# A change to a kernel

A Trainium2 kernel in raw Bass. Each change is traced through the code before it is run; then its result is given, and at the end why.

## The inputs

From the reference program:

~~~python
kernel_name = 'mk_vit_tower_postln_d1_tok_img1024_r4_6b3ebd'
~~~

The reference program's inputs, by name, type and shape:

~~~text
x: float32 [16, 3, 96, 96]
L0_tok_W_lin: float32 [256, 768]
L0_tok_b_lin: float32 [256]
L0_tok_class_token: float32 [1, 1, 256]
L0_tok_position_embeddings: float32 [1, 37, 256]
L0_attn_Wq: float32 [256, 1024]
L0_attn_Wk: float32 [256, 1024]
L0_attn_Wv: float32 [256, 512]
L0_attn_Wa: float32 [256, 8]
L0_attn_Wb: float32 [256, 8]
L0_attn_Wg: float32 [256, 512]
L0_attn_Wo: float32 [512, 256]
L0_attn_A_log: float32 [8]
L0_attn_dt_bias: float32 [8]
L0_attn_conv_q: float32 [1024, 4]
L0_attn_conv_k: float32 [1024, 4]
L0_attn_conv_v: float32 [512, 4]
L0_attn_o_norm_w: float32 [64]
L0_ffn_weight_q: int8 [256, 256]
L0_ffn_weight_scale: float32 [256]
L0_ffn_bias: float32 [256]
~~~

## The kernel

This version passes the check below. Parts that the changes do not touch are left out, as marked.

~~~python
from contextlib import ExitStack
import numpy as np
import concourse.bass as bass
from concourse import mybir
F32 = mybir.dt.float32
BF16 = mybir.dt.bfloat16
I8 = mybir.dt.int8
I32 = mybir.dt.int32
ALU = mybir.AluOpType
ACT = mybir.ActivationFunctionType
AX = mybir.AxisListType
P = 128
NSEQ, T, TP = 16, 37, 40
SEAT = 64
NCP = NSEQ // 2
ROWS = SEAT + TP
NTOK = NSEQ * T
HSEQ = NSEQ // 2
HTOK = HSEQ * T
D = 256
DC = D // P
NF = 6
NPATCH = T - 1
HPATCH = HSEQ * NPATCH
H, KD, VD = 8, 128, 64
NPAIR = H // 2
KS = 4
BL = 10
NB = TP // BL
CW = NCP * TP
EPS_NORM2 = 1e-12
EPS_RMS = 1e-5
EPS_LN = 1e-5
EPS_Q = 1e-6
MAGIC = 12582912.0
LOWM, LOWU = BL // 2, BL // 2 - 1
LOWN = (LOWM - 1) * LOWU
HIGHN = (BL - LOWM) * (BL - 1)
NR = LOWN + HIGHN
TRI = 2 * BL
QCOL = 488
PARA = 32
XPW = KS - 1 + NSEQ * TP
NC = 5
WARM = 8
NT = 5
TAIL = NTOK - (NT - 1) * P
GROUPS = ((0, 1, 2), (3, 4))
LN_STEPS = tuple(2 * len(g) + 1 for g in GROUPS)
Q_STEPS = tuple(len(g) + 2 for g in GROUPS)
C_ID = 0
C_IDB = C_ID + P
C_ME = C_IDB + CW
C_MD = C_ME + TP
C_LOC = C_MD + TP
C_END = C_LOC + BL
ZEROED = NC + 2 + 4 + 1 + 6
def rows_of(n):
    return P if n < NT - 1 else TAIL
def group_of(n):
    return 0 if n < len(GROUPS[0]) else 1
def vit_layer(nc, xT, wlin, wq, wk, wv, wg, wab, wo, pos, vecs, taps, adt, onw, consts, sels, wffn, fvec, out):
    with ExitStack() as ctx:
        def sb(name, shape, dt=F32):
            return ctx.enter_context(nc.sbuf_tensor(name, shape, dt))
        def bank2(name):
            return ctx.enter_context(nc.psum_tensor(name, [P, 2, 512], F32))
        def sem(name):
            return ctx.enter_context(nc.semaphore(name))
# ... lines 70 to 73 left out
        vec_sb = sb("vec_sb", [P, 2, DC])
        tap_sb = sb("tap_sb", [P, NPAIR * NC * KS])
        wab_sb = sb("wab_sb", [P, DC, 2 * H])
        adt_sb = sb("adt_sb", [PARA + H, 2])
        onw_sb = sb("onw_sb", [P, 1])
        wk_sb = sb("wk_sb", [P, NPAIR, DC, 2 * KD])
        wq_sb = sb("wq_sb", [P, NPAIR, DC, 2 * KD])
        wv_sb = sb("wv_sb", [P, NPAIR, DC, 2 * VD])
        wg_sb = sb("wg_sb", [P, NPAIR, DC, 2 * VD])
        wo_sb = sb("wo_sb", [P, NPAIR, D])
        wf8 = sb("wf8", [P, DC * D // 4], I32)
        wf = sb("wf", [P, DC, D], BF16)
        fv_sb = sb("fv_sb", [P, 2, D])
        idb16 = sb("idb16", [P, P], BF16)
        hT = sb("hT", [P, DC, NTOK])
        clsp = sb("clsp", [P, DC])
        posb = sb("posb", [P, DC, NPATCH])
        ebeta = sb("ebeta", [ROWS, NCP * H])
        ebeta1 = sb("ebeta1", [ROWS, NCP * H])
        rbeta = sb("rbeta", [ROWS, NCP * H])
        beta = sb("beta", [ROWS, NCP, H])
        expA = sb("expA", [PARA + H, 1])
        negA = sb("negA", [PARA + H, 1])
        zabs, zexp, zln, zpos, zsp = [sb(n, [PARA + H, HTOK]) for n in ("zabs", "zexp", "zln", "zpos", "zsp")]
        alpha = sb("alpha", [PARA + H, CW])
        rest = [sb(f"rest{j}", [PARA + H, CW]) for j in range(2)]
        mid = sb("mid", [PARA + H, CW], BF16)
        parts = sb("parts", [ROWS, 2, CW], BF16)
        sel32 = sb("sel32", [ROWS, H * ROWS])
        sel = sb("sel", [ROWS, H * ROWS], BF16)
        xp = [sb(f"xp{c}", [P, XPW]) for c in range(NC)]
        conv = [sb(f"conv{c}", [P, NTOK]) for c in range(NC)]
        KQ = [sb(f"KQ{h}", [P, NSEQ, 2, TP]) for h in range(2)]
        qsq = [sb(f"qsq{h}", [P, NSEQ, TP]) for h in range(2)]
        vT = sb("vT", [P, NSEQ * SEAT])
        gateT = sb("gateT", [P, NPAIR, NTOK])
        dec = [sb(f"dec{h}", [ROWS, CW]) for h in range(2)]
        E = [[sb(f"E{p}{h}", [ROWS, NCP, 2, TP]) for h in range(2)] for p in range(2)]
        Xd = sb("Xd", [ROWS, 2, NCP, TP])
        xg = sb("xg", [ROWS, 2 * NCP, BL])
        xgd = sb("xgd", [ROWS, 2 * NCP, BL])
        xgc = sb("xgc", [ROWS, 2 * NCP, BL])
        n2r = sb("n2r", [ROWS, 2 * NCP])
        n2 = sb("n2", [ROWS, 2 * NCP])
        rk2 = sb("rk2", [ROWS, 2 * NCP])
        cs = sb("cs", [ROWS, 2 * NCP])
        kn = [sb(f"kn{p}", [ROWS, 2 * NCP]) for p in range(2)]
        eq = sb("eq", [ROWS, 2, 2, NCP])
        half_c = sb("half_c", [ROWS, 2 * NCP])
        mhalf_c = sb("mhalf_c", [P, NCP])
        spr = [sb(f"spr{h}", [ROWS, NCP, NR]) for h in range(2)]
        tri = sb("tri", [ROWS, 2, NCP, BL])
        tric = sb("tric", [ROWS, 2, NCP, BL])
        tmp = sb("tmp", [ROWS, 2, NCP, BL])
        T0 = [sb(f"T0{h}", [ROWS, NCP, TP]) for h in range(2)]
        ZP = [sb(f"ZP{h}", [ROWS, NCP, 2 * TP]) for h in range(2)]
        R = sb("R", [ROWS, NCP, 2, VD])
        y = [sb(f"y{h}", [ROWS, NCP, VD]) for h in range(2)]
        osb = [sb(f"osb{h}", [ROWS, NCP, VD]) for h in range(2)]
        osq = [sb(f"osq{h}", [ROWS, NCP, VD]) for h in range(2)]
        osum = [sb(f"osum{h}", [ROWS, NCP]) for h in range(2)]
# ... lines 135 to 137 left out
        OT = sb("OT", [P, NPAIR, NTOK])
        def tiles_in(flat, j=0):
            return flat[:, j * NT * D:(j + 1) * NT * D].rearrange("p (n d) -> p n d", d=D)
# ... lines 141 to 165 left out
        PA, PS, PR, PY = bank2("PA"), bank2("PS"), bank2("PR"), bank2("PY")
        PSN = PS[:, :, :].rearrange("p b n -> p (b n)").rearrange("p (n c) -> p n c", c=P)
        PYN = PY[:, :, :].rearrange("p b n -> p (b n)").rearrange("p (n c) -> p n c", c=P)
        SC = (PSN, PYN)
        PAN = PA[:, :, :].rearrange("p b n -> p (b n)").rearrange("p (n c) -> p n c", c=P)
        PX = [(PR[:, 0, :], PR[:, 1, :], PS[:, 0, :])[n // 2][0:rows_of(n), (n % 2) * D:(n % 2 + 1) * D] for n in range(NT)]
        PF = [(PY[:, 0, :], PY[:, 1, :], PS[:, 1, :])[n // 2][0:rows_of(n), (n % 2) * D:(n % 2 + 1) * D] for n in range(NT)]
        PQT = [PA[:, group_of(n), :].bitcast(BF16)[:, (n % 3) * DC * P:(n % 3 + 1) * DC * P]
               .rearrange("p (c t) -> p c t", c=DC)[:, :, 0:rows_of(n)] for n in range(NT)]
        small_loaded = sem("small_loaded")
        cst_loaded = sem("cst_loaded")
        sel_loaded = sem("sel_loaded")
        wk_loaded = [sem(f"wk_loaded{p}") for p in range(NPAIR)]
        wq_loaded = [sem(f"wq_loaded{p}") for p in range(NPAIR)]
        wv_loaded = [sem(f"wv_loaded{p}") for p in range(NPAIR)]
        wg_loaded = [sem(f"wg_loaded{p}") for p in range(NPAIR)]
        tail_loaded = sem("tail_loaded")
        patch_loaded = [sem(f"patch_loaded{j}") for j in range(NF)]
        late_patch_loaded = [sem(f"late_patch_loaded{j}") for j in range(NF)]
        zeroed = sem("zeroed")
        warm_zeroed = sem("warm_zeroed")
        patch_done = sem("patch_done")
        h_step = sem("h_step")
        beta_done = sem("beta_done")
        alphaz_done = sem("alphaz_done")
        beta_act = sem("beta_act")
        alpha_act = sem("alpha_act")
        alpha_dve = sem("alpha_dve")
        beta_dve = sem("beta_dve")
        parts_step = sem("parts_step")
        proj_done = [sem(f"proj_done{c}") for c in range(NC)]
        xp_copied = [sem(f"xp_copied{c}") for c in range(NC)]
        gate_done = sem("gate_done")
        gate_silu = sem("gate_silu")
        conv0_made = [sem(f"conv0_made{c}") for c in range(NC)]
        conv_tap = [sem(f"conv_tap{c}") for c in range(NC)]
        silu_done = [sem(f"silu_done{c}") for c in range(NC)]
        sq_done = sem("sq_done")
        qnorm_done = sem("qnorm_done")
        eq_made = sem("eq_made")
        vtrans_done = sem("vtrans_done")
        r_made = sem("r_made")
        spread_a_done = sem("spread_a_done")
        decay_scanned = sem("decay_scanned")
        scores_done = sem("scores_done")
        e_made = sem("e_made")
        xd_made = sem("xd_made")
        em_made = sem("em_made")
        blk_step = sem("blk_step")
        kn_made = sem("kn_made")
        xgc_made = sem("xgc_made")
        spread_made = sem("spread_made")
        rep_done = sem("rep_done")
        tri_step = sem("tri_step")
        t0_made = sem("t0_made")
        zp_done = sem("zp_done")
        zp_copied = sem("zp_copied")
        solve_done = sem("solve_done")
        y_made = sem("y_made")
        osb_made = sem("osb_made")
        osq_made = sem("osq_made")
        o_step = sem("o_step")
        onrm_made = sem("onrm_made")
        ogn_made = sem("ogn_made")
        otrans_done = sem("otrans_done")
        ot_made = sem("ot_made")
# ... lines 232 to 255 left out
        def _(sp):
# ... lines 257 to 278 left out
            sp.wait_ge(late_res_made, 2)
            sp.dma_start(out[4 * P:NTOK, :], res[0:TAIL, 4, :]).then_inc(stored, 16)
            sp.wait_ge(stored, 16 * 3)
        @block.gpsimd
        def _(gp):
            for c in range(NC):
                gp.memset(xp[c][:, :], 0.0).then_inc(zeroed, 1)
            gp.memset(alpha[:, :], 0.0).then_inc(zeroed, 1)
            gp.memset(parts[:, :, :], 0.0).then_inc(zeroed, 1)
            for h in range(2):
                gp.memset(KQ[h][:, :, :, T:], 0.0).then_inc(zeroed, 1)
                gp.memset(qsq[h][:, :, T:], 0.0).then_inc(zeroed, 1)
            gp.memset(vT[:, :].rearrange("p (n s) -> p n s", s=SEAT)[:, :, T:], 0.0).then_inc(zeroed, 1)
            gp.memset(half_c[:, :], 0.5).then_inc(zeroed, 1)
            gp.memset(mhalf_c[:, :], -0.5).then_inc(zeroed, 1)
            gp.memset(ones[:, :], 1.0).then_inc(zeroed, 1)
            gp.memset(mv1[:, :, :], 0.0).then_inc(zeroed, 1)
            gp.memset(mv2[:, :, :], 0.0).then_inc(zeroed, 1)
            gp.memset(amax[:, :], 1.0).then_inc(zeroed, 1)
            gp.wait_ge(cst_loaded, 16)
            gp.wait_ge(zeroed, ZEROED)
            def own_block(h, v):
                gp.wait_ge(e_made, 2 * v + h + 1)
                if v > 0:
                    gp.wait_ge(blk_step, 6 * (v - 1) + 1)
                gp.tensor_tensor(Xd[:, h, :, :], E[v % 2][h][:, :, 0, :], mask_d.unsqueeze(1).broadcast_to([ROWS, NCP, TP]),
                                 ALU.mult).then_inc(xd_made, 1)
            def off_diagonal(h, v):
                gp.wait_ge(xd_made, 2 * v + h + 1)
                gp.tensor_tensor(E[v % 2][h][:, :, 0, :], E[v % 2][h][:, :, 0, :], mask_e.unsqueeze(1).broadcast_to([ROWS, NCP, TP]),
                                 ALU.mult).then_inc(em_made, 1)
            def k_norm(v):
                gp.wait_ge(blk_step, 6 * v + 4)
                if v > 1:
                    gp.wait_ge(r_made, 2 * (v - 1))
                gp.tensor_tensor(kn[v % 2][:, :], n2[:, :], half_c[:, :], ALU.pow).then_inc(kn_made, 1)
            def o_scale(h, u):
                gp.wait_ge(o_step, 4 * u + 2 * h + 2)
                gp.tensor_tensor(onrm[h][:, :], omean[h][:, :], mhalf_c[0:ROWS, :], ALU.pow).then_inc(onrm_made, 1)
            def o_normed(h, u):
                gp.wait_ge(onrm_made, 2 * u + h + 1)
                gp.wait_ge(osb_made, 2 * u + h + 1)
                if u > 0:
                    gp.wait_ge(otrans_done, 2 * u)
                gp.tensor_tensor(ogn[:, :, h, :], osb[h][:, :, :], onrm[h][:, :].unsqueeze(2).broadcast_to([ROWS, NCP, VD]),
                                 ALU.mult).then_inc(ogn_made, 1)
            for u in range(-1, NPAIR):
                v = u + 1
                if v < NPAIR:
                    own_block(0, v)
                    own_block(1, v)
                if u > 0:
                    for h in range(2):
                        o_scale(h, u - 1)
                        o_normed(h, u - 1)
                if v < NPAIR:
                    k_norm(v)
                    off_diagonal(0, v)
                    off_diagonal(1, v)
            for h in range(2):
                o_scale(h, NPAIR - 1)
                o_normed(h, NPAIR - 1)
            gp.wait_ge(tail_loaded, 16 * 4)
            def deviation(g, norm):
                step, rs, made = ((ln1_step, rs1, rs1_made), (ln2_step, rs2, rs2_made))[norm]
                t = slice(GROUPS[g][0], GROUPS[g][-1] + 1)
                gp.wait_ge(step[g], LN_STEPS[g])
                gp.tensor_tensor(rs[:, t], ve[:, norm, t], mhalf_c[:, 0:len(GROUPS[g])], ALU.pow).then_inc(made, 1)
            def with_bias(n):
                gp.wait_ge(h1_made, n + 1)
                r = rows_of(n)
                gp.tensor_tensor(h1b[0:r, n, :], h1[0:r, n, :], fv_sb[0:r, 1, :], ALU.add).then_inc(h1b_made, 1)
            def residual(n):
                gp.wait_ge(scaled_made, n + 1)
                gp.wait_ge(h1b_made, n + 1)
                gp.tensor_tensor(x2[:, n, :], f2[:, n, :], h1b[:, n, :], ALU.add).then_inc(x2_made[0], 1)
            deviation(0, 0)
            deviation(1, 0)
            for n in range(NT):
                with_bias(n)
            for n in GROUPS[0]:
                residual(n)
            deviation(0, 1)
            deviation(1, 1)
        @block.scalar
        def _(act):
            act.dma_start(pos_sb[:, :, :], pos).then_inc(small_loaded, 16)
            act.dma_start(vec_sb[:, :, :], vecs).then_inc(small_loaded, 16)
            act.dma_start(wab_sb[:, :, :], wab).then_inc(small_loaded, 16)
            act.dma_start(adt_sb[:, :], adt).then_inc(small_loaded, 16)
            act.dma_start(tap_sb[:, :], taps).then_inc(small_loaded, 16)
            def copy_xp(c, w):
                if w > 0:
                    act.wait_ge(conv_tap[c], 3 * w)
                dst = xp[c][:, KS - 1:XPW].rearrange("p (n t) -> p n t", t=TP)
                for half in range(2):
                    act.wait_ge(proj_done[c], 2 * w + half + 1)
                    act.activation(dst[:, half * HSEQ:(half + 1) * HSEQ, 0:T],
                                   PA[:, half, 0:HTOK].rearrange("p (n t) -> p n t", t=T),
                                   ACT.Copy).then_inc(xp_copied[c], 1)
            def tap0(c, w):
                act.wait_ge(xp_copied[c], 2 * w + 2)
                if w > 0:
                    act.wait_ge(silu_done[c], w)
                j = (w * NC + c) * KS
                act.activation(conv[c][:, :].rearrange("p (n t) -> p n t", t=T),
                               xp[c][:, 0:NSEQ * TP].rearrange("p (n t) -> p n t", t=TP)[:, :, 0:T], ACT.Copy,
                               scale=tap_sb[:, j:j + 1]).then_inc(conv0_made[c], 1)
            def silu(c, w):
                act.wait_ge(conv_tap[c], 3 * w + 3)
                src = conv[c][:, :].rearrange("p (n t) -> p n t", t=T)
                if c < 4:
                    if w > 0:
                        act.wait_ge(scores_done, 2 * (w - 1) + c // 2 + 1)
                    dst = KQ[c // 2][:, :, c % 2, 0:T]
                else:
                    if w > 0:
                        act.wait_ge(vtrans_done, 2 * w)
                    dst = vT[:, :].rearrange("p (n s) -> p n s", s=SEAT)[:, :, 0:T]
                act.activation(dst, src, ACT.Silu).then_inc(silu_done[c], 1)
            def square_q(h, v):
                act.wait_ge(silu_done[2 * h + 1], v + 1)
                if v > 0:
                    act.wait_ge(qnorm_done, 2 * (v - 1) + h + 1)
                act.activation(qsq[h][:, :, 0:T], KQ[h][:, :, 1, 0:T], ACT.Square).then_inc(sq_done, 1)
            def gate(p):
                for half in range(2):
                    act.wait_ge(gate_done, 2 * p + half + 1)
                    act.activation(gateT[:, p, half * HTOK:(half + 1) * HTOK], PA[:, half, 0:HTOK],
                                   ACT.Silu).then_inc(gate_silu, 1)
            def copy_zp(h, half, u):
                act.wait_ge(zp_done, 4 * u + 2 * h + half + 1)
                n = slice(half * NCP // 2, (half + 1) * NCP // 2)
                act.activation(ZP[h][:, n, :], SC[h][0:ROWS, n, 0:2 * TP], ACT.Copy).then_inc(zp_copied, 1)
            def copy_o(h, u):
                act.wait_ge(solve_done, 8 * u + 6 + h + 1)
                if u > 0:
                    act.wait_ge(ogn_made, 2 * (u - 1) + h + 1)
                act.activation(osq[h][:, :, :].rearrange("p n v -> p (n v)"), PY[0:ROWS, h, :], ACT.Square).then_inc(osq_made, 1)
                act.activation(osb[h][:, :, :].rearrange("p n v -> p (n v)"), PY[0:ROWS, h, :], ACT.Copy).then_inc(osb_made, 1)
            def softplus():
                act.wait_ge(alphaz_done, 1)
                act.activation(zabs[:, :], PY[0:PARA + H, 0, 0:HTOK], ACT.Abs, bias=adt_sb[:, 1:2]).then_inc(alpha_act, 1)
                act.wait_ge(alpha_act, 2)
                act.activation(zexp[:, :], zabs[:, :], ACT.Exp, scale=-1.0).then_inc(alpha_act, 1)
                act.wait_ge(alpha_act, 3)
                act.activation(zln[:, :], zexp[:, :], ACT.Ln, bias=1.0).then_inc(alpha_act, 1)
            def exp_alpha():
                act.wait_ge(alpha_dve, 3)
                act.activation(alpha[:, :].rearrange("p (n t) -> p n t", t=TP)[:, :, 1:T],
                               zsp[:, :].rearrange("p (n t) -> p n t", t=T)[:, :, 1:T],
                               ACT.Exp, scale=negA[:, 0:1]).then_inc(alpha_act, 1)
            def exp_beta():
                act.wait_ge(beta_done, 1)
                act.activation(ebeta[:, :], PR[0:ROWS, 0, 0:NCP * H], ACT.Exp, scale=-1.0).then_inc(beta_act, 1)
            act.wait_ge(small_loaded, 16 * 5)
            act.activation(expA[:, :], adt_sb[:, 0:1], ACT.Exp).then_inc(alpha_act, 1)
            act.wait_ge(zeroed, ZEROED)
            copy_xp(0, 0)
            tap0(0, 0)
            softplus()
            copy_xp(1, 0)
            exp_alpha()
            tap0(1, 0)
            exp_beta()
            copy_xp(2, 0)
            tap0(2, 0)
            silu(0, 0)
            copy_xp(3, 0)
            tap0(3, 0)
            silu(1, 0)
            square_q(0, 0)
            silu(2, 0)
            for u in range(-1, NPAIR):
                v, w = u + 1, u + 2
                if u < 0:
                    copy_xp(0, w)
                    tap0(0, w)
                    silu(3, v)
                    square_q(1, v)
                    copy_xp(1, w)
                    tap0(1, w)
                else:
                    if w < NPAIR:
                        copy_xp(0, w)
                        tap0(0, w)
                    silu(4, u)
                    if w < NPAIR:
                        copy_xp(1, w)
                    for h in range(2):
                        copy_zp(h, 0, u)
                        copy_zp(h, 1, u)
                    if w < NPAIR:
                        tap0(1, w)
                if w < NPAIR:
                    silu(0, w)
                    copy_xp(2, w)
                    tap0(2, w)
                    silu(1, w)
                    square_q(0, w)
                    copy_xp(3, w)
                    tap0(3, w)
                    silu(2, w)
                if u >= 0:
                    gate(u)
                if v < NPAIR:
                    copy_xp(4, v)
                    tap0(4, v)
                if u >= 0:
                    copy_o(0, u)
                    copy_o(1, u)
                if w < NPAIR:
                    silu(3, w)
                    square_q(1, w)
            def norm1(n):
                act.wait_ge(nm1_made, group_of(n) + 1)
                r = rows_of(n)
                act.activation(h1[0:r, n, :], PX[n], ACT.Identity, bias=nm1[0:r, n:n + 1],
                               scale=rs1[0:r, n:n + 1]).then_inc(h1_made, 1)
            def rounded(n):
                g, r = group_of(n), rows_of(n)
                act.wait_ge(q_step[g], Q_STEPS[g])
                act.activation(hr[0:r, n, :], h1[0:r, n, :], ACT.Copy, bias=MAGIC, scale=rqs[0:r, n:n + 1]).then_inc(hr_made, 1)
            def integers(n):
                r = rows_of(n)
                act.wait_ge(hr_made, n + 1)
                act.activation(hq[0:r, n, :], hr[0:r, n, :], ACT.Copy, bias=-MAGIC).then_inc(hq_made, 1)
            def norm2(n):
                act.wait_ge(nmr_made, 1)
                act.activation(res[:, n, :], x2[:, n, :], ACT.Identity, bias=nmr[:, n:n + 1],
                               scale=rs2[:, n:n + 1]).then_inc(res_made, 1)
            for n in range(NT):
                norm1(n)
            rounded(0)
            rounded(1)
            integers(0)
            rounded(2)
# ... lines 516 to 524 left out
        def _(dve):
            dve.memset(warm[:, :], 0.0).then_inc(warm_zeroed, 1)
            dve.wait_ge(small_loaded, 16 * 5)
            for m in range(DC):
                dve.tensor_scalar(posb[:, m, :], pos_sb[:, m, 1:T], vec_sb[:, 0, m:m + 1], None, ALU.add).then_inc(h_step, 1)
            dve.tensor_tensor(clsp[:, :], vec_sb[:, 1, :], pos_sb[:, :, 0], ALU.add).then_inc(h_step, 1)
            dve.wait_ge(zeroed, ZEROED)
            dve.wait_ge(h_step, 3)
            hv = hT[:, :, :].rearrange("p c (n t) -> p c n t", t=T)
            for m in range(DC):
                dve.tensor_copy(hv[:, m, :, 0], clsp[:, m:m + 1].broadcast_to([P, NSEQ])).then_inc(h_step, 1)
            for half in range(2):
                for m in range(DC):
                    dve.wait_ge(patch_done, half * DC + m + 1)
                    src = (PA, PS)[m][:, half, 0:HPATCH].rearrange("p (n t) -> p n t", t=NPATCH)
                    dve.tensor_tensor(hv[:, m, half * HSEQ:(half + 1) * HSEQ, 1:T], src,
                                      posb[:, m:m + 1, :].broadcast_to([P, HSEQ, NPATCH]),
                                      ALU.add).then_inc(h_step, 1)
            def tap(c, j, w):
                if j == 1:
                    dve.wait_ge(conv0_made[c], w + 1)
                else:
                    dve.wait_ge(conv_tap[c], 3 * w + j - 1)
                i = (w * NC + c) * KS + j
                y_c = conv[c][:, :].rearrange("p (n t) -> p n t", t=T)
                dve.scalar_tensor_tensor(y_c, xp[c][:, j:j + NSEQ * TP].rearrange("p (n t) -> p n t", t=TP)[:, :, 0:T],
                                         tap_sb[:, i:i + 1], y_c, ALU.mult, ALU.add).then_inc(conv_tap[c], 1)
            def taps(c, w):
                for j in range(1, KS):
                    tap(c, j, w)
            def softplus_max():
                dve.wait_ge(alpha_act, 2)
                dve.tensor_scalar(zpos[:, :], PY[0:PARA + H, 0, 0:HTOK], adt_sb[:, 1:2], 0.0, ALU.add, ALU.max).then_inc(alpha_dve, 1)
            def softplus_sum():
                dve.wait_ge(alpha_act, 4)
                dve.wait_ge(alpha_dve, 2)
                dve.tensor_tensor(zsp[:, :], zln[:, :], zpos[:, :], ALU.add).then_inc(alpha_dve, 1)
            def make_beta():
                dve.wait_ge(beta_act, 1)
                dve.tensor_scalar(ebeta1[:, :], ebeta[:, :], 1.0, None, ALU.add).then_inc(beta_dve, 1)
                dve.wait_ge(beta_dve, 1)
                dve.reciprocal(rbeta[:, :], ebeta1[:, :]).then_inc(beta_dve, 1)
                dve.wait_ge(beta_dve, 2)
                dve.tensor_scalar(beta[:, :, :].rearrange("p n h -> p (n h)"), rbeta[:, :], 2.0, None, ALU.mult).then_inc(beta_dve, 1)
# ... lines 569 to 583 left out
            def scan(h, v):
                dve.wait_ge(spread_a_done, 2 * v + h + 1)
                if v > 0:
                    dve.wait_ge(e_made, 2 * (v - 1) + h + 1)
                dve.tensor_tensor_scan(dec[h][:, :], PR[0:ROWS, h, 0:CW], idb, 0.0,
                                       ALU.mult, ALU.add).then_inc(decay_scanned, 1)
            def decayed(h, v):
                dve.wait_ge(decay_scanned, 2 * v + h + 1)
                dve.wait_ge(scores_done, 2 * v + h + 1)
                if v > 1:
                    dve.wait_ge(zp_done, 4 * (v - 2) + 2 * h + 2)
                dve.tensor_tensor(E[v % 2][h][:, :, :, :], SC[h][0:ROWS, :, 0:2 * TP].rearrange("p n (x t) -> p n x t", t=TP),
                                  dec[h][:, :].rearrange("p (n t) -> p n t", t=TP).unsqueeze(2).broadcast_to([ROWS, NCP, 2, TP]),
                                  ALU.mult).then_inc(e_made, 1)
            def block_scales(v):
                b = 6 * v
                dve.wait_ge(xd_made, 2 * v + 2)
                dve.tensor_reduce(xg[:, :, :], Xd[:, :, :, :].rearrange("p h n (b m) -> p (h n) m b", m=BL),
                                  AX.X, ALU.add).then_inc(blk_step, 1)
                dve.wait_ge(blk_step, b + 1)
                dve.tensor_tensor(xgd[:, :, :], xg[:, :, :], place.unsqueeze(1).broadcast_to([ROWS, 2 * NCP, BL]),
                                  ALU.mult).then_inc(blk_step, 1)
                dve.wait_ge(blk_step, b + 2)
                dve.tensor_reduce(n2r[:, :], xgd[:, :, :], AX.X, ALU.add).then_inc(blk_step, 1)
                dve.wait_ge(blk_step, b + 3)
                if v > 0:
# ... lines 610 to 616 left out
            def scaled_block(v):
                dve.wait_ge(blk_step, 6 * v + 6)
                if v > 0:
                    dve.wait_ge(rep_done, 2 * v)
                dve.tensor_tensor(xgc[:, :, :], xg[:, :, :], cs[:, :].unsqueeze(2).broadcast_to([ROWS, 2 * NCP, BL]),
                                  ALU.mult).then_inc(xgc_made, 1)
# ... lines 623 to 633 left out
            def q_norm(v):
                dve.wait_ge(rep_done, 2 * v + 2)
                if v > 1:
                    dve.wait_ge(o_step, 4 * (v - 2) + 4)
                dve.tensor_scalar(eq[:, v % 2, :, :], PR[0:ROWS, :, QCOL:QCOL + NCP],
                                  EPS_NORM2, EPS_RMS, ALU.max, ALU.mult).then_inc(eq_made, 1)
            def sub_start(v):
                if v > 0:
                    dve.wait_ge(t0_made, 2 * v)
                dve.tensor_copy(tri[:, :, :, :].rearrange("p h n u -> p (h n) u"),
                                place.unsqueeze(1).broadcast_to([ROWS, 2 * NCP, BL])).then_inc(tri_step, 1)
            def sub_product(m, v):
                at = (m - 1) * LOWU if m < LOWM else LOWN + (m - LOWM) * (BL - 1)
                entries = PR[0:ROWS, :, 0:NCP * NR].rearrange("p h (n r) -> p h n r", r=NR)[:, :, :, at:at + m]
                dve.wait_ge(rep_done, 2 * v + 2)
                dve.wait_ge(tri_step, v * TRI + 2 * (BL - m) - 1)
                dve.tensor_tensor(tmp[:, :, :, 0:m], entries, tri[:, :, :, m:m + 1].broadcast_to([ROWS, 2, NCP, m]),
                                  ALU.mult).then_inc(tri_step, 1)
            def sub_difference(m, v):
                dve.wait_ge(tri_step, v * TRI + 2 * (BL - m))
                dve.tensor_tensor(tri[:, :, :, 0:m], tri[:, :, :, 0:m], tmp[:, :, :, 0:m], ALU.subtract).then_inc(tri_step, 1)
            def sub_end(v):
                dve.wait_ge(tri_step, v * TRI + TRI - 1)
                dve.tensor_tensor(tric[:, :, :, :].rearrange("p h n u -> p (h n) u"),
                                  tri[:, :, :, :].rearrange("p h n u -> p (h n) u"),
                                  cs[:, :].unsqueeze(2).broadcast_to([ROWS, 2 * NCP, BL]), ALU.mult).then_inc(tri_step, 1)
            def expand(h, v):
                dve.wait_ge(tri_step, v * TRI + TRI)
                if v > 0:
                    dve.wait_ge(zp_done, 4 * (v - 1) + 2 * h + 2)
                dve.tensor_tensor(T0[h][:, :, :].rearrange("p n (b u) -> p n b u", u=BL),
                                  tric[:, h, :, :].unsqueeze(2).broadcast_to([ROWS, NCP, NB, BL]),
                                  mask_d.rearrange("p (b u) -> p b u", u=BL).unsqueeze(1).broadcast_to([ROWS, NCP, NB, BL]),
                                  ALU.mult).then_inc(t0_made, 1)
            def rhs(half, v):
                dve.wait_ge(kn_made, v + 1)
                if v > 0:
                    dve.wait_ge(y_made, 6 * v)
                dve.wait_ge(vtrans_done, 2 * v + half + 1)
                n = slice(half * NCP // 2, (half + 1) * NCP // 2)
                dve.tensor_tensor(R[:, n, :, :], PAN[0:ROWS, n, :].rearrange("p n (h v) -> p n h v", h=2),
                                  kn[v % 2][:, :].rearrange("p (h n) -> p n h", h=2)[:, n, :].unsqueeze(3).broadcast_to([ROWS, NCP // 2, 2, VD]),
                                  ALU.mult).then_inc(r_made, 1)
            def y_round(h, j, u):
                dve.wait_ge(solve_done, 8 * u + 2 * j + h + 1)
                dve.tensor_tensor(y[h][:, :, :], R[:, :, h, :],
                                  PY[0:ROWS, h, :].rearrange("p (n v) -> p n v", v=VD),
                                  ALU.subtract).then_inc(y_made, 1)
            def o_norm(h, u):
                dve.wait_ge(osq_made, 2 * u + h + 1)
                if u > 0:
                    dve.wait_ge(onrm_made, 2 * (u - 1) + h + 1)
                dve.tensor_reduce(osum[h][:, :], osq[h][:, :, :], AX.X, ALU.add).then_inc(o_step, 1)
                dve.wait_ge(o_step, 4 * u + 2 * h + 1)
                dve.wait_ge(eq_made, u + 1)
                dve.scalar_tensor_tensor(omean[h][:, :], osum[h][:, :], 1.0 / VD, eq[:, u % 2, h, :],
                                         ALU.mult, ALU.add).then_inc(o_step, 1)
            def gated(u):
                dve.wait_ge(otrans_done, 2 * u + 2)
                dve.wait_ge(gate_silu, 2 * u + 2)
                dve.tensor_tensor(OT[:, u, :].rearrange("p (n t) -> p n t", t=T),
                                  PA[:, :, :].rearrange("p b n -> p (b n)").rearrange("p (n s) -> p n s", s=SEAT)[:, :, 0:T],
                                  gateT[:, u, :].rearrange("p (n t) -> p n t", t=T), ALU.mult).then_inc(ot_made, 1)
            dve.wait_ge(alpha_act, 1)
            dve.tensor_scalar(negA[:, :], expA[:, :], -1.0, None, ALU.mult).then_inc(alpha_dve, 1)
            taps(0, 0)
            softplus_max()
            softplus_sum()
            taps(1, 0)
            make_beta()
            dve.wait_ge(cst_loaded, 16)
            taps(2, 0)
            taps(3, 0)
            def out_weights():
                dve.wait_ge(tail_loaded, 16 * 4)
                dve.tensor_scalar(wo_sb[:, :, :], wo_sb[:, :, :], onw_sb[:, 0:1], None, ALU.mult).then_inc(wo_ready, 1)
            def ffn_weights():
                dve.tensor_copy(wf[:, :, :].rearrange("p c n -> p (c n)"), wf8[:, :].bitcast(I8)).then_inc(ffn_weights_made, 1)
                dve.tensor_copy(idb16[:, :], ident).then_inc(ffn_weights_made, 1)
            for u in range(-1, NPAIR):
                v, w = u + 1, u + 2
                front, back, ahead = v < NPAIR, u >= 0, w < NPAIR
                if front:
                    scan(0, v)
                    scan(1, v)
                if back:
                    tap(4, 1, u)
                if front:
                    decayed(0, v)
                if back:
                    tap(4, 2, u)
                    tap(4, 3, u)
                if front:
                    decayed(1, v)
                if u > 0:
                    o_norm(0, u - 1)
                    o_norm(1, u - 1)
                if ahead:
                    tap(0, 1, w)
                    tap(0, 2, w)
                if front:
                    block_scales(v)
                    scaled_block(v)
                    spread(0, v)
                    spread(1, v)
                    sub_start(v)
                if back:
                    rhs(0, u)
                    rhs(1, u)
                if ahead:
                    tap(0, 3, w)
                    tap(1, 1, w)
                if u == -1:
                    split_alpha()
                if u == NPAIR - 1:
                    out_weights()
                    ffn_weights()
                if front:
                    q_norm(v)
                for m in range(BL - 1, 0, -1):
                    if front:
                        sub_product(m, v)
                    if ahead and m == 9: tap(1, 2, w)
                    if ahead and m == 7: tap(1, 3, w)
                    if ahead and m in (5, 4, 3): tap(2, 6 - m, w)
                    if front:
                        sub_difference(m, v)
                    if back and m in (8, 7, 6, 5, 4, 3):
                        y_round(m % 2, (8 - m) // 2, u)
                    if u > 0 and m == 7:
# ... lines 764 to 773 left out
            def bank_full(n):
                return min(n // 2 * 2 + 2, NT)
            def moments(g, norm, step):
                st, mv = ((st1, mv1), (st2, mv2))[norm]
                k = len(GROUPS[g])
                t = slice(GROUPS[g][0], GROUPS[g][-1] + 1)
                for i, n in enumerate(GROUPS[g]):
                    r = rows_of(n)
                    dve.wait_ge(step[g], i + 1)
                    dve.bn_aggr(mv[0:r, n, :], st[0:r, n, :]).then_inc(step[g], 1)
                dve.wait_ge(step[g], 2 * k)
                dve.tensor_scalar(ve[:, norm, t], mv[:, t, 1], EPS_LN, None, ALU.add).then_inc(step[g], 1)
            def stats(g):
                for n in GROUPS[g]:
                    r = rows_of(n)
                    dve.wait_ge(x1_done, bank_full(n))
                    dve.bn_stats(st1[0:r, n, :], PX[n]).then_inc(ln1_step[g], 1)
                moments(g, 0, ln1_step)
            def centre(g, mv, rs, nm, made, done):
                t = slice(GROUPS[g][0], GROUPS[g][-1] + 1)
                dve.wait_ge(made, g + 1)
                dve.scalar_tensor_tensor(nm[:, t], mv[:, t, 0], -1.0, rs[:, t], ALU.mult, ALU.mult).then_inc(done, 1)
# ... lines 796 to 805 left out
            def clip(g):
                for n in GROUPS[g]:
                    dve.wait_ge(qT_done, GROUPS[g][-1] + 1)
                    dve.tensor_scalar(hqT[:, n, :, 0:rows_of(n)], PQT[n], -128.0, 127.0, ALU.max, ALU.min).then_inc(hqT_made, 1)
            def scaled(g):
                for n in GROUPS[g]:
                    r = rows_of(n)
                    dve.wait_ge(ffn_done, min(bank_full(n), GROUPS[g][-1] + 1))
                    dve.scalar_tensor_tensor(f2[0:r, n, :], PF[n], qs[0:r, n:n + 1], fv_sb[0:r, 0, :],
                                             ALU.mult, ALU.mult).then_inc(scaled_made, 1)
            def residuals():
                for n in GROUPS[1]:
                    r = rows_of(n)
                    dve.wait_ge(scaled_made, n + 1)
                    dve.wait_ge(h1b_made, n + 1)
                    dve.tensor_tensor(x2[0:r, n, :], f2[0:r, n, :], h1b[0:r, n, :], ALU.add).then_inc(x2_made[1], 1)
            def stats2(g):
                for i, n in enumerate(GROUPS[g]):
                    r = rows_of(n)
                    dve.wait_ge(x2_made[g], i + 1)
                    dve.bn_stats(st2[0:r, n, :], x2[0:r, n, :]).then_inc(ln2_step[g], 1)
                moments(g, 1, ln2_step)
            def late_norm2():
                dve.wait_ge(rs2_made, 2)
                for n in GROUPS[1]:
                    r = rows_of(n)
                    dve.tensor_scalar(res[0:r, n, :], x2[0:r, n, :], mv2[0:r, n, 0:1], rs2[0:r, n:n + 1],
                                      ALU.subtract, ALU.mult).then_inc(late_res_made, 1)
# ... lines 834 to 849 left out
        def _(pe):
# ... lines 851 to 853 left out
            for half in range(2):
                for j in range(NF):
                    if half == 0:
                        pe.wait_ge(patch_loaded[j], 32)
                    else:
                        pe.wait_ge(late_patch_loaded[j], 16)
                    for m in range(DC):
# ... lines 861 to 865 left out
            def take(half, sem, value):
                if read[half] is not None:
                    pe.wait_ge(*read[half])
                read[half] = (sem, value)
            w_of = ((wk_sb, wk_loaded, 0), (wq_sb, wq_loaded, 0), (wk_sb, wk_loaded, 1), (wq_sb, wq_loaded, 1), (wv_sb, wv_loaded, 0))
            def project(c, w, halves=(0, 1)):
                wt, landed, h = w_of[c]
                pe.wait_ge(landed[w], 16)
                for half in halves:
                    take(half, xp_copied[c], 2 * w + half + 1)
                    for k in range(DC):
                        mm = pe.matmul(PA[:, half, 0:HTOK], wt[:, w, k, h * KD:(h + 1) * KD],
                                       hT[:, k, half * HTOK:(half + 1) * HTOK], start=(k == 0), stop=(k == DC - 1))
                    mm.then_inc(proj_done[c], 1)
            def gates(p, halves=(0, 1)):
                pe.wait_ge(wg_loaded[p], 16)
                for half in halves:
                    take(half, gate_silu, 2 * p + half + 1)
                    for k in range(DC):
                        mm = pe.matmul(PA[:, half, 0:HTOK], wg_sb[:, p, k, :],
                                       hT[:, k, half * HTOK:(half + 1) * HTOK], start=(k == 0), stop=(k == DC - 1))
                    mm.then_inc(gate_done, 1)
            def alpha_of():
                for par in range(2):
                    for c in range(DC):
                        mm = pe.matmul(PY[par * PARA:par * PARA + H, 0, 0:HTOK], wab_sb[:, c, 0:H],
                                       hT[:, c, :].rearrange("p (n x t) -> p n x t", x=2, t=T)[:, :, par, :],
                                       start=(c == 0), stop=(c == DC - 1))
                mm.then_inc(alphaz_done, 1)
            def beta_of():
                for n in range(NCP):
                    for s in range(2):
                        for c in range(DC):
                            at = (2 * n + s) * T
                            mm = pe.matmul(PR[s * SEAT:s * SEAT + T, 0, n * H:(n + 1) * H], hT[:, c, at:at + T], wab_sb[:, c, H:2 * H],
                                           start=(c == 0), stop=(c == DC - 1))
                mm.then_inc(beta_done, 1)
            def spread_alpha(h, v):
# ... lines 904 to 909 left out
                if v == 0:
                    n = PARA + H
                    mm = pe.matmul(PR[0:ROWS, h, 0:CW], sel32[0:n, at:at + ROWS], alpha[:, :], start=True, stop=True)
                else:
                    for j in range(2):
                        mm = pe.matmul(PR[0:ROWS, h, 0:CW], sel[:, at:at + ROWS], parts[:, j, :], start=(j == 0), stop=(j == 1))
                mm.then_inc(spread_a_done, 1)
            def scores(h, v):
# ... lines 918 to 921 left out
                if h == 1 and v > 1:
                    pe.wait_ge(osb_made, 2 * (v - 1))
                for n in range(NCP):
                    for s in range(2):
# ... lines 926 to 928 left out
            def q_norm(h, v):
                pe.wait_ge(sq_done, 2 * v + h + 1)
                pe.wait_ge(decay_scanned, 2 * v + h + 1)
                for n in range(NCP):
                    for s in range(2):
                        mm = pe.matmul(PR[s * SEAT:s * SEAT + TP, h, QCOL + n:QCOL + n + 1], qsq[h][:, 2 * n + s, :], ones[:, :],
                                       start=True, stop=True)
                mm.then_inc(qnorm_done, 1)
            def replicate(h, v):
                pe.wait_ge(spread_made, 4 * v + 2 * h + 2)
                pe.wait_ge(decay_scanned, 2 * v + h + 1)
                for s in range(2):
                    r = slice(s * SEAT, s * SEAT + TP)
                    mm = pe.matmul(PR[r, h, 0:NCP * NR], cst[r, C_MD:C_MD + TP],
                                   spr[h][r, :, :].rearrange("p n r -> p (n r)"), start=True, stop=True)
                mm.then_inc(rep_done, 1)
            def v_trans(v):
                pe.wait_ge(silu_done[4], v + 1)
                for half in range(2):
                    take(half, r_made, 2 * v + half + 1)
                    for n in range(half * NCP // 2, (half + 1) * NCP // 2):
                        mm = pe.transpose(PAN[0:ROWS, n, :], vT[:, n * P:n * P + ROWS], ident)
                    mm.then_inc(vtrans_done, 1)
            def zp(h, u):
                pe.wait_ge(t0_made, 2 * u + h + 1)
                pe.wait_ge(em_made, 2 * u + h + 1)
                if u + 1 < NPAIR:
                    pe.wait_ge(e_made, 2 * (u + 1) + h + 1)
                for half in range(2):
                    for n in range(half * NCP // 2, (half + 1) * NCP // 2):
                        for s in range(2):
                            r = slice(s * SEAT, s * SEAT + TP)
                            mm = pe.matmul(SC[h][r, n, 0:2 * TP], T0[h][r, n, :],
                                           E[u % 2][h][r, n, :, :].rearrange("p x t -> p (x t)"), start=True, stop=True)
                    mm.then_inc(zp_done, 1)
            def solve(h, j, u):
                if j == 0:
                    pe.wait_ge(zp_copied, 4 * u + 4)
                    pe.wait_ge(r_made, 2 * u + 2)
                    if u > 0:
                        pe.wait_ge(osb_made, 2 * (u - 1) + h + 1)
                else:
                    pe.wait_ge(y_made, 6 * u + 2 * (j - 1) + h + 1)
                at = TP if j == NB - 1 else 0
                for n in range(NCP):
                    for s in range(2):
                        r = slice(s * SEAT, s * SEAT + TP)
                        mm = pe.matmul(PY[r, h, n * VD:(n + 1) * VD], ZP[h][r, n, at:at + TP],
                                       y[h][r, n, :] if j else R[r, n, h, :], start=True, stop=True)
                mm.then_inc(solve_done, 1)
            def o_trans(u):
                pe.wait_ge(ogn_made, 2 * u + 2)
                for half in range(2):
                    take(half, ot_made, u + 1)
                    for n in range(half * NCP // 2, (half + 1) * NCP // 2):
                        mm = pe.transpose(PAN[:, n, 0:ROWS], ogn[:, n, :, :].rearrange("p h v -> p (h v)"), cst[0:ROWS, C_ID:C_ID + ROWS])
                    mm.then_inc(otrans_done, 1)
            def attn_out(n, pairs):
                t = slice(n * P, n * P + rows_of(n))
                last = n % 2 == 1 or n == NT - 1
                if 0 in pairs:
                    for c in range(DC):
                        pe.matmul(PX[n][:, c * P:(c + 1) * P], hT[:, c, t], ident, start=(c == 0 and n % 2 == 0), stop=False)
                for k in pairs:
                    mm = pe.matmul(PX[n], OT[:, k, t], wo_sb[:, k, :], start=False, stop=(k == NPAIR - 1 and last))
                return mm
            pe.wait_ge(small_loaded, 16 * 5)
            read[:] = [(h_step, 7), (h_step, 9)]
            project(0, 0)
            alpha_of()
            project(1, 0)
            beta_of()
            project(2, 0)
            project(3, 0)
            pe.wait_ge(cst_loaded, 16)
            pe.wait_ge(sel_loaded, 16)
            pe.wait_ge(alpha_act, 5)
            for u in range(-1, NPAIR):
                v, w = u + 1, u + 2
                front, back, ahead = v < NPAIR, u >= 0, w < NPAIR
                if u == 0:
                    pe.wait_ge(parts_step, 7)
                if front:
                    spread_alpha(0, v)
                    spread_alpha(1, v)
                    scores(0, v)
                if ahead:
                    project(0, w)
                if front:
                    scores(1, v)
                if ahead:
                    project(1, w)
                if back:
                    zp(0, u)
                    v_trans(u)
                    zp(1, u)
                if front:
                    q_norm(0, v)
                    q_norm(1, v)
                if ahead:
                    project(2, w)
                if front:
                    replicate(0, v)
                    replicate(1, v)
                if u == NPAIR - 1:
                    pe.wait_ge(wo_ready, 1)
                for j in range(NB):
                    for h in range(2):
                        if back:
                            solve(h, j, u)
                    if u > 0 and j == 0:
                        o_trans(u - 1)
                    if ahead and j in (1, 2):
                        project(3, w, (j - 1,))
                    if back and j in (2, 3):
                        gates(u, (j - 2,))
                    if u == NPAIR - 1 and j < NB - 1:
                        attn_out(j, range(u - 1))
                if front:
                    project(4, v)
                if u == NPAIR - 1:
                    attn_out(3, range(u - 1))
                    attn_out(4, range(u - 1))
                    pe.wait_ge(ot_made, u)
                    for n in range(NT):
                        attn_out(n, (u - 1,))
            o_trans(NPAIR - 1)
            pe.wait_ge(ot_made, NPAIR)
            for n in range(NT):
                attn_out(n, (NPAIR - 1,)).then_inc(x1_done, 1)
            def q_trans(n):
                r = rows_of(n)
                pe.wait_ge(hq_made, n + 1)
                for c in range(DC):
                    mm = pe.transpose(PQT[n][:, c, :], hq[0:r, n, c * P:(c + 1) * P], idb16[0:r, 0:r])
                mm.then_inc(qT_done, 1)
            def ffn(n):
                pe.wait_ge(hqT_made, n + 1)
                if n == 3:
                    pe.wait_ge(scaled_made, 3)
                for c in range(DC):
                    mm = pe.matmul(PF[n], hqT[:, n, c, 0:rows_of(n)], wf[:, c, :], start=(c == 0), stop=(c == DC - 1))
                mm.then_inc(ffn_done, 1)
# ... lines 1072 to 1077 left out
def constants():
# ... lines 1079 to 1085 left out
    c[:, C_IDB:C_IDB + CW] = np.tile((loc[:, None] == t[None]) & valid, (1, NCP))
# ... lines 1087 to 1090 left out
def selectors():
    c = np.zeros((ROWS, H, ROWS), np.float32)
    side = np.arange(ROWS) // SEAT
    for part in range(2):
        for par in range(2):
            for h in range(H):
                c[part * SEAT + par * PARA + h, h, :] = side == par
    return c.reshape(ROWS, H * ROWS)
def by_pair(w, width):
    return w.reshape(DC, P, NPAIR, width).transpose(2, 1, 0, 3)
def kernel(**inputs):
# ... lines 1102 to 1104 left out
    g = lambda n: a["L0_" + n]
    x = a["x"].reshape(NSEQ, 3, 6, 16, 6, 16).transpose(1, 3, 5, 0, 2, 4).reshape(NF, P, 2, HPATCH).transpose(2, 0, 1, 3)
    wlin = g("tok_W_lin").T.reshape(NF, P, D)
    pos = g("tok_position_embeddings")[0].T.reshape(DC, P, T).transpose(1, 0, 2)
    vecs = np.stack([g("tok_b_lin").reshape(DC, P).T, g("tok_class_token").reshape(DC, P).T], 1)
    ck = g("attn_conv_k").reshape(NPAIR, 2, KD, KS)
    cq = g("attn_conv_q").reshape(NPAIR, 2, KD, KS)
    cv = g("attn_conv_v").reshape(NPAIR, 2 * VD, KS)
    taps = np.stack([ck[:, 0], cq[:, 0], ck[:, 1], cq[:, 1], cv], 1)
    wab = np.concatenate([g("attn_Wa"), g("attn_Wb")], 1).reshape(DC, P, 2 * H).transpose(1, 0, 2)
# ... lines 1115 to 1131 left out
    args = [nc.dram_tensor(k, v.shape, mybir.dt.from_np(v.dtype), kind="ExternalInput").ap() for k, v in arrays.items()]
    out = nc.dram_tensor("out_rows", (NTOK, D), F32, kind="ExternalOutput").ap()
    vit_layer(nc, *args, out)
    r = run(nc, [arrays], core_ids=[0])
    return np.ascontiguousarray(r.results[0]["out_rows"].reshape(NSEQ, T, D))
~~~

## The check

Each version is built for the chip and then run in the instruction-level simulator with its race detector on. The run must end, and the outputs must be finite and agree with the reference within bounds. A version can fail by a data race, a semaphore race, a deadlock, NaN or inf, wrong values, a read of memory that it has not written, or a refusal by the build. The simulator fills memory that was never written with NaN and refuses most reads of bytes that still belong to an earlier tile. The race detector takes semaphore waits and drains, with what follows from them, as order. Queue order serves between TensorE's matmuls and transposes, except in the row-tile case below; on another engine it does not order a compute instruction's write after an earlier compute instruction's read, whatever the distance. It also counts as data races, when nothing orders them, two engines on one PSUM bank and 32-partition quadrant, reads included; two matmuls from different row tiles of one tiling mode into one bank and quadrant; and two Pool instructions in which different Q7 cores both read or both write the same 16 partitions, the cores being counted from each operand's start partition. A wait on an engine's compute instruction covers its earlier compute instructions. Most reads of SBUF or PSUM bytes last written under another tensor's name are refused, padding included.

## Change 1, to the kernel above

~~~diff
--- before.py
+++ after.py
@@ -103,6 +103,7 @@
         sel = sb("sel", [ROWS, H * ROWS], BF16)
         xp = [sb(f"xp{c}", [P, XPW]) for c in range(NC)]
         conv = [sb(f"conv{c}", [P, NTOK]) for c in range(NC)]
+        vpart = [sb(f"vpart{j}", [P, NTOK]) for j in range(1, KS)]
         KQ = [sb(f"KQ{h}", [P, NSEQ, 2, TP]) for h in range(2)]
         qsq = [sb(f"qsq{h}", [P, NSEQ, TP]) for h in range(2)]
         vT = sb("vT", [P, NSEQ * SEAT])
@@ -200,6 +201,7 @@
         conv0_made = [sem(f"conv0_made{c}") for c in range(NC)]
         conv_tap = [sem(f"conv_tap{c}") for c in range(NC)]
         silu_done = [sem(f"silu_done{c}") for c in range(NC)]
+        vpart_made = sem("vpart_made")
         sq_done = sem("sq_done")
         qnorm_done = sem("qnorm_done")
         eq_made = sem("eq_made")
@@ -307,6 +309,13 @@
                 gp.wait_ge(xd_made, 2 * v + h + 1)
                 gp.tensor_tensor(E[v % 2][h][:, :, 0, :], E[v % 2][h][:, :, 0, :], mask_e.unsqueeze(1).broadcast_to([ROWS, NCP, TP]),
                                  ALU.mult).then_inc(em_made, 1)
+            def v_sums(u):
+                gp.wait_ge(conv0_made[4], u + 1)
+                for j in range(1, KS):
+                    gp.wait_ge(vpart_made, 3 * u + j)
+                    if j > 1:
+                        gp.wait_ge(conv_tap[4], 3 * u + j - 1)
+                    gp.tensor_tensor(conv[4][:, :], conv[4][:, :], vpart[j - 1][:, :], ALU.add).then_inc(conv_tap[4], 1)
             def k_norm(v):
                 gp.wait_ge(blk_step, 6 * v + 4)
                 if v > 1:
@@ -327,6 +336,8 @@
                 if v < NPAIR:
                     own_block(0, v)
                     own_block(1, v)
+                if u >= 0:
+                    v_sums(u)
                 if u > 0:
                     for h in range(2):
                         o_scale(h, u - 1)
@@ -369,7 +380,10 @@
             act.dma_start(tap_sb[:, :], taps).then_inc(small_loaded, 16)
             def copy_xp(c, w):
                 if w > 0:
-                    act.wait_ge(conv_tap[c], 3 * w)
+                    if c < 4:
+                        act.wait_ge(conv_tap[c], 3 * w)
+                    else:
+                        act.wait_ge(vpart_made, 3 * w)
                 dst = xp[c][:, KS - 1:XPW].rearrange("p (n t) -> p n t", t=TP)
                 for half in range(2):
                     act.wait_ge(proj_done[c], 2 * w + half + 1)
@@ -384,6 +398,14 @@
                 act.activation(conv[c][:, :].rearrange("p (n t) -> p n t", t=T),
                                xp[c][:, 0:NSEQ * TP].rearrange("p (n t) -> p n t", t=TP)[:, :, 0:T], ACT.Copy,
                                scale=tap_sb[:, j:j + 1]).then_inc(conv0_made[c], 1)
+            def v_products(w):
+                for j in range(1, KS):
+                    if w > 0:
+                        act.wait_ge(conv_tap[4], 3 * (w - 1) + j)
+                    i = (w * NC + 4) * KS + j
+                    act.activation(vpart[j - 1][:, :].rearrange("p (n t) -> p n t", t=T),
+                                   xp[4][:, j:j + NSEQ * TP].rearrange("p (n t) -> p n t", t=TP)[:, :, 0:T], ACT.Copy,
+                                   scale=tap_sb[:, i:i + 1]).then_inc(vpart_made, 1)
             def silu(c, w):
                 act.wait_ge(conv_tap[c], 3 * w + 3)
                 src = conv[c][:, :].rearrange("p (n t) -> p n t", t=T)
@@ -462,7 +484,6 @@
                     if w < NPAIR:
                         copy_xp(0, w)
                         tap0(0, w)
-                    silu(4, u)
                     if w < NPAIR:
                         copy_xp(1, w)
                     for h in range(2):
@@ -470,6 +491,7 @@
                         copy_zp(h, 1, u)
                     if w < NPAIR:
                         tap0(1, w)
+                    silu(4, u)
                 if w < NPAIR:
                     silu(0, w)
                     copy_xp(2, w)
@@ -484,6 +506,7 @@
                 if v < NPAIR:
                     copy_xp(4, v)
                     tap0(4, v)
+                    v_products(v)
                 if u >= 0:
                     copy_o(0, u)
                     copy_o(1, u)
@@ -716,13 +739,8 @@
                 if front:
                     scan(0, v)
                     scan(1, v)
-                if back:
-                    tap(4, 1, u)
                 if front:
                     decayed(0, v)
-                if back:
-                    tap(4, 2, u)
-                    tap(4, 3, u)
                 if front:
                     decayed(1, v)
                 if u > 0:
@@ -954,6 +972,8 @@
                 pe.wait_ge(em_made, 2 * u + h + 1)
                 if u + 1 < NPAIR:
                     pe.wait_ge(e_made, 2 * (u + 1) + h + 1)
+                elif h == 1:
+                    pe.wait_ge(osb_made, 2 * u)
                 for half in range(2):
                     for n in range(half * NCP // 2, (half + 1) * NCP // 2):
                         for s in range(2):
@@ -1020,11 +1040,12 @@
                     project(1, w)
                 if back:
                     zp(0, u)
-                    v_trans(u)
                     zp(1, u)
                 if front:
                     q_norm(0, v)
                     q_norm(1, v)
+                if back:
+                    v_trans(u)
                 if ahead:
                     project(2, w)
                 if front:
~~~

### Trace

**Step 1. The hunks.**
- `vpart`: three new SBUF tensors `[P, NTOK]` F32, 592 × 4 = 2368 bytes per partition each, 7104 in all.
- `vpart_made`: one new semaphore.
- Pool `v_sums(u)`: three in-place adds on `conv[4]`, incrementing `conv_tap[4]`. Called after `own_block(1, v)` when `u >= 0`.
- `copy_xp`: for c = 4 it waits on `vpart_made` rather than `conv_tap`.
- ScalarE `v_products(w)`: three scaled copies of `xp[4]` into `vpart`, called after `tap0(4, v)`.
- `silu(4, u)` moves behind the `copy_zp` calls and `tap0(1, w)`.
- DVE loses `tap(4, 1..3, u)`.
- `zp` gains, for the last pair and h = 1, `pe.wait_ge(osb_made, 2 * u)`.
- `v_trans(u)` moves from between the two `zp` calls to after both `q_norm` calls.

**Step 2. Space, shapes and operands.** The printed tensors come to about 166,700 bytes per partition, and part of the allocation is left out, so the total cannot be formed. Adding estimates for `cst`, the patch and linear-weight buffers and `ogn` gives roughly 200,000 with `vpart`, against about 208 KiB; nothing printed points to an overflow.
`v_products` reads `xp[4][:, j:j + 640]`; at j = 3 it ends at 643 = `XPW`. The tap column is `(w*5+4)*4+j`, at most 79 of 80. `vpart[j-1]` is written over all 16 × 37 = 592 columns, so the flat read in `v_sums` meets only written bytes under that name. ScalarE takes a `[P,1]` scale, and the Pool add has SBUF operands only, which its lack of PSUM access requires.

**Step 3. Does `v_sums` read or write early?** For u = 0 it waits for `conv0_made[4]` ≥ 1, then `vpart_made` ≥ 1, 2, 3. The second add waits for `conv_tap[4]` ≥ 1 and the third for ≥ 2, so each in-place read follows the previous Pool write by semaphore. The Trainium skill's GPSIMD page warns that consecutive Pool instructions do not synchronise the Q7 cores; here every operand starts at partition 0, so each core meets its own 16 partitions, and the waits stand as well.
For u = 3 the values are 4, then 10, 11, 12, with `conv_tap[4]` 10 and 11. ScalarE supplies four `tap0(4, ·)` and twelve products. The counts agree.

**Step 4. Are the buffers reused safely?** `vpart[j-1]` at w = 1 is rewritten after `conv_tap[4]` ≥ j, the Pool add that read it; at w = 3 after 6 + j. `xp[4]` is rewritten by `copy_xp(4, w)` after `vpart_made` ≥ 3w, the last product of w - 1; that wait also covers the earlier `tap0(4, w-1)` on ScalarE. The products themselves need both halves of `xp[4]`, and `tap0` just ahead waited for `xp_copied[4]` ≥ 2w + 2. `conv[4]` is rewritten by `tap0(4, w)` after `silu_done[4]` ≥ w; that silu waited for `conv_tap[4]` ≥ 3w, all sums of the previous pair. `conv_tap[4]` now has Pool as its only incrementer, and `vpart_made` only ScalarE, so no wait can be met by a different engine's increment.

**Step 5. What went with the removed DVE taps?** They carried `conv0_made[4]` ≥ u + 1 and waits on DVE's own taps. Does a later DVE write lean on these? `decayed(h, v)` has `decay_scanned`, `scores_done` and `zp_done`. `block_scales` rewrites `xg`, which DVE's own `scaled_block(v-1)` read; `xd_made` ≥ 2v + 2 comes from Pool after `e_made` ≥ 2v + 2, and that covers all earlier DVE work. `o_norm` rewrites `osum` after `onrm_made`, which followed `o_step`. `tap(0, 1, w)` has `conv0_made[0]`. `rhs` has `y_made` ≥ 6u, `kn_made` and `vtrans_done`. None needs the lost wait.

**Step 6. What went with the moved `v_trans`?** `zp(1, u)` writes `PYN`, the PY banks. The old `v_trans` waited for `silu_done[4]`, which covered ScalarE's `copy_o` of the previous pair reading PY. Now, for u = 1 and 2, `scores(1, v)` with v > 1 waits for `osb_made` ≥ 2(v-1) = 2u before PE reaches `zp(1, u)`. At u = 0 no `copy_o` exists. At u = 3 there are no scores, and the new branch waits for `osb_made` ≥ 6, exactly the six copies of pairs 0 to 2. DVE's `y_round` reads of PY for pair 2 precede the final solves through `y_made`, and those solves precede `copy_o`. So PY is ordered.
`zp(0, 3)` writes PS: `copy_zp` for pair 2 is covered by `zp_copied` ≥ 12 in `solve`.
PA: neither `zp` nor `q_norm` calls `take`, so the chain stays `project(1, w)`, `v_trans(u)`, `project(2, w)`. PR: `q_norm` waits for `decay_scanned` ≥ 2v + h + 1, and nothing between the old and new place reads PR on ScalarE.

**Step 7. Can the reordered queues lock up?** Middle trip u = 1, v = 2, w = 3.
ScalarE reaches `copy_zp(·, 1)` before `silu(4, 1)`. PE runs `zp(0, 1)`, `zp(1, 1)` first; they need `t0_made` and `em_made` from the previous trip and `e_made` ≥ 5 and 6. DVE makes those from scans and scores with no need of `v_trans(1)`. Then `q_norm(0/1, 2)` needs `sq_done` ≥ 5 and 6, both squared at the end of ScalarE's previous trip. Then `v_trans(1)` waits for `silu_done[4]` ≥ 2.
`silu(4, 1)` needs `conv_tap[4]` ≥ 6. Pool arrives there after `own_block(1, 2)`, which needs only `e_made` ≥ 6; its products came from ScalarE's trip u = 0. DVE's `rhs` follows `v_trans`; later ScalarE work such as `silu(0, 3)` waits for the DVE tap after `rhs`, and `silu(4, 1)` already lies ahead of it.
At trip u = -1, `v_products(0)` has no cross-wait. At u = 3 Pool has no `own_block` and needs only products of trip 2; PE's `osb_made` ≥ 6 comes from ScalarE's end of trip 2, whose solves are earlier on PE. No cycle appears. The left-out waits of `scores`, `spread` and `block_scales` are unaltered and not judged.

**Step 8. Values.** Conv tap 0 plus taps 1, 2, 3 are summed in the same sequence in fp32, with each product rounded separately. `silu(4, u)` still waits for `vtrans_done` ≥ 2u before replacing `vT`. The values should agree.

**Step 9. Weighing.** The riskiest new access is `zp(1, 3)` writing PY without the transposes ahead of it; `pe.wait_ge(osb_made, 2 * u)` closes it. The remaining doubt is space in the unseen allocations. The forecast is that the version passes.

Verdict before the run: it passes the check (chance of passing: 87 in 100).

### Result

The version passed the check. It also gave the right result on a Trainium2 chip.

## Why change 1 passed

A near version failed with a data race:

~~~text
PsumBankConflict: PSUM bank conflict (core 0): Activation READ(PY) and the earlier PE WRITE(PY) both use PSUM bank 6, partitions 0-31, and nothing orders them: the earlier instruction is PE instruction #989 and engine Activation is only synchronized with PE instructions through #966.
Prior Instruction I-2626 :  PE Matmult out=[dt.float32@PY_set+384:[[1024, 40], [1, 80]]] in=[dt.float32@E11_set+240:[[640, 40], [1, 80]], dt.float32@T01_set+120:[[320, 40], [1, 40]]] start_tensor_calc=True stop_tensor_calc=True tile_size=(64, 64) tile_position=(0, 0) 
[cut]
~~~

From that version to this one:

~~~diff
--- before.py
+++ after.py
@@ -973,4 +973,6 @@
                 if u + 1 < NPAIR:
                     pe.wait_ge(e_made, 2 * (u + 1) + h + 1)
+                elif h == 1:
+                    pe.wait_ge(osb_made, 2 * u)
                 for half in range(2):
                     for n in range(half * NCP // 2, (half + 1) * NCP // 2):
~~~

The exposed access is `zp(1, 3)`, which writes `PYN`, the PY banks. Before the change, `v_trans(u)` ran ahead of `zp(1, u)`. Its `pe.wait_ge(silu_done[4], v + 1)` covered ScalarE's earlier `copy_o` reads of PY. The change moves `v_trans` behind both `zp` calls.

For u = 1 and 2, `pe.wait_ge(osb_made, 2 * (v - 1))` in `scores(1, v)` still gives 2 and 4. At u = 3 there are no scores, so only `elif h == 1: pe.wait_ge(osb_made, 2 * u)` orders it: osb_made ≥ 6, the six `copy_o` calls of pairs 0 to 2.

The near version lacks just those lines. Its message names a PE Matmult writing PY with inputs `E11` and `T01`. `E11` fits odd u, and u = 1 has the wait in `scores`, so this is `zp(1, 3)`, the only call in which the added wait runs. `PY+384` is n = 3. Bank 6 is PY's first bank if the four pairs lie in declaration order. The ScalarE read is then likely in `copy_o(0, 2)`; the part of the message shown prints no ScalarE id.

The deciding rule comes from the check and the Trainium skill's PSUM page: two engines on one bank and quadrant need an order.

The trace in hindsight. The forecast was right. Step 6 decided it: it lists what `v_trans` had protected and closes u = 3 with osb_made ≥ 6.

Step 7 has two false phrases, neither affecting the outcome. It says own_block(1, 2) "needs only `e_made` ≥ 6"; it also waits for `blk_step` ≥ 7, supplied by `block_scales(1)` one trip earlier. It says sq_done 5 and 6 are "both squared at the end of ScalarE's previous trip"; `square_q(0, w)` runs mid-trip, before `copy_xp(3, w)`, and only `square_q(1, w)` ends it.

Step 2's 166,700 is the printed sum without `vpart` (166,664; with it 173,768). Its "roughly 200,000" is a guess over left-out lines; the passing build settles the space doubt. The runs also settle the deadlock and value doubts.

To carry over. When a PE block that waits on another engine moves past a PSUM write, list which reads that wait covered and check every loop trip, above all the last, where waits in skipped blocks such as `scores` vanish.
